# A change to a kernel

A Trainium2 kernel in raw Bass. Each change is traced through the code before it is run; then its result is given, and at the end why.

## The inputs

From the reference program:

~~~python
kernel_name = 'mk_seq_postln_d1_jaxref_r8_9f6494'
_drawn_inputs = setup_inputs
def setup_inputs(seed: int=0):
    np.random.seed(seed)
    _w = jnp.asarray
    def _L0_attn_setup():
        import jax, jax.numpy as jnp
        import numpy as np
        import math
        DIM = 128
        NUM_HEADS = 16
        HEAD_DIM = DIM // NUM_HEADS
        BATCH = 4
        SEQ = 512
        def _feature_map(x, R):
            x = x / math.sqrt(HEAD_DIM)
            proj = jnp.einsum('bhnd,dm->bhnm', x, R)
            sq_norm = jnp.sum(x * x, axis=-1, keepdims=True)
            return jnp.exp(proj - 0.5 * sq_norm)
        key = jax.random.key(seed)
        ks = jax.random.split(key, 10)
        s = 1.0 / math.sqrt(DIM)
        return {'x': jax.random.normal(ks[0], (BATCH, SEQ, DIM), dtype=jnp.float32), 'Wq': jax.random.normal(ks[1], (DIM, DIM), dtype=jnp.float32) * s, 'bq': jax.random.normal(ks[2], (DIM,), dtype=jnp.float32) * 0.01, 'Wk': jax.random.normal(ks[3], (DIM, DIM), dtype=jnp.float32) * s, 'bk': jax.random.normal(ks[4], (DIM,), dtype=jnp.float32) * 0.01, 'Wv': jax.random.normal(ks[5], (DIM, DIM), dtype=jnp.float32) * s, 'bv': jax.random.normal(ks[6], (DIM,), dtype=jnp.float32) * 0.01, 'Wo': jax.random.normal(ks[7], (DIM, DIM), dtype=jnp.float32) * s, 'bo': jax.random.normal(ks[8], (DIM,), dtype=jnp.float32) * 0.01, 'R': jax.random.normal(ks[9], (HEAD_DIM, HEAD_DIM), dtype=jnp.float32) * 0.4}
    _L0_attn_in = _L0_attn_setup()
    def _L0_ffn_setup():
        import jax, jax.numpy as jnp
        import numpy as np
        E, H, I, K = (8, 128, 256, 2)
        B, S = (4, 256)
        key = jax.random.key(seed)
        k1, k2, k3, k4 = jax.random.split(key, 4)
        x = jax.random.normal(k1, (B, S, H), dtype=jnp.float32)
        router_w = jax.random.uniform(k2, (E, H), dtype=jnp.float32, minval=-1.0, maxval=1.0) / np.sqrt(H).astype(np.float32)
        w13 = jax.random.normal(k3, (E, H, 2 * I), dtype=jnp.float32) * 0.02
        w2 = jax.random.normal(k4, (E, I, H), dtype=jnp.float32) * 0.02
        return {'x': x, 'router_w': router_w, 'w13': w13, 'w2': w2}
    _L0_ffn_in = _L0_ffn_setup()
    _d = {'L0_attn_x': _L0_attn_in['x'], 'L0_attn_Wq': _L0_attn_in['Wq'], 'L0_attn_bq': _L0_attn_in['bq'], 'L0_attn_Wk': _L0_attn_in['Wk'], 'L0_attn_bk': _L0_attn_in['bk'], 'L0_attn_Wv': _L0_attn_in['Wv'], 'L0_attn_bv': _L0_attn_in['bv'], 'L0_attn_Wo': _L0_attn_in['Wo'], 'L0_attn_bo': _L0_attn_in['bo'], 'L0_attn_R': _L0_attn_in['R'], 'L0_ffn_router_w': _L0_ffn_in['router_w'], 'L0_ffn_w13': _L0_ffn_in['w13'], 'L0_ffn_w2': _L0_ffn_in['w2']}
    _x0 = _d['L0_attn_x']
    _d['L0_attn_x'] = jax.random.normal(jax.random.fold_in(jax.random.key(seed), 1), (32, 256, 128), dtype=_x0.dtype)
    del _x0
    return _d
def setup_inputs(seed=0):
    import zlib
    import numpy as np
    out = dict(_drawn_inputs(seed))
    spreads = {}
    factors = {'L0_attn_bq': 8.0,
     'L0_attn_bk': 8.0,
     'L0_attn_bo': 8.0,
     'L0_ffn_router_w': 8.0,
     'L0_ffn_w13': 8.0,
     'L0_ffn_w2': 8.0}
    for name, (base, spread) in spreads.items():
        noise = np.random.default_rng([zlib.crc32(name.encode()), seed]).standard_normal(out[name].shape)
        drawn = base * np.exp(spread * noise) if base else spread * noise
        out[name] = jnp.asarray(drawn.astype(out[name].dtype))
    for name, factor in factors.items():
        out[name] = (out[name] * factor).astype(out[name].dtype)
    return out
~~~

## The kernel

This version passes the check below. Parts that the changes do not touch are left out, as marked.

~~~python
from contextlib import ExitStack
import numpy as np
import concourse.bass as bass
from concourse import mybir
ALU = mybir.AluOpType
ACT = mybir.ActivationFunctionType
F32 = mybir.dt.float32
F32R = mybir.dt.float32r
BF16 = mybir.dt.bfloat16
U32 = mybir.dt.uint32
I32 = mybir.dt.int32
AX_X = mybir.AxisListType.X
P = 128
DIM = 128
HEADS = 16
HEAD_DIM = DIM // HEADS
BATCHES, SEQ = 32, 256
TOKENS = BATCHES * SEQ
EXPERTS = 8
INNER = 256
TOP_K = 2
LN_EPS = 1e-5
GT = 4
GROUPS = TOKENS // (GT * P)
TILES = TOKENS // P
HALVES = 2
HALF_GROUPS = GROUPS // HALVES
CONSTANTS = 10
PAYLOAD = 4
ROW = DIM + PAYLOAD
CHOICES = TOP_K * TOKENS
HALF_CHOICES = CHOICES // HALVES
UNROLL = 12
BLOCKS = -(-(HALF_CHOICES // P + EXPERTS - 1) // UNROLL) * UNROLL
REGION = TOKENS // HALVES + P
HALF_ROWS = EXPERTS * REGION + UNROLL * P
FILLS = HALVES * (EXPERTS + UNROLL)
TURNS = HALVES * BLOCKS // UNROLL
LEAD = 4
Q, K, QR, KR = range(4)
HALF_PAIRS = HALF_GROUPS // 2
QUADS = HALF_GROUPS // 4
FIRST_PAIRS = TURNS // 2 + 1
def moe_kernel(nc, x, weights_fold, weights_rest, w13, w2, out):
    with ExitStack() as ctx:
        def sb(name, shape, dt=F32):
            return ctx.enter_context(nc.sbuf_tensor(name, shape, dt))
        def bank(name, shape, dt=F32):
            return ctx.enter_context(nc.psum_tensor(name, shape, dt))
        def sem(name):
            return ctx.enter_context(nc.semaphore(name))
        sorted_rows = nc.dram_tensor("sorted_rows", [HALVES * HALF_ROWS, ROW], F32, kind="Internal").ap()
        expert_out = nc.dram_tensor("expert_out", [CHOICES + FILLS * P, DIM], F32, kind="Internal").ap()
        fold_s = sb("fold_s", [P, 3 * DIM + 2])
        r_s, wq_s, wk_s = (fold_s[:, n * DIM:(n + 1) * DIM] for n in range(3))
        bq_s, bk_s = fold_s[:, 3 * DIM:3 * DIM + 1], fold_s[:, 3 * DIM + 1:3 * DIM + 2]
        rest_s = sb("rest_s", [P, 6 * DIM + EXPERTS])
        wvT_s, woT_s, bv_s, bo_s = (rest_s[:, n * DIM:(n + 1) * DIM] for n in range(2, 6))
        router_in = rest_s[:, 6 * DIM:6 * DIM + EXPERTS]
        router_s = sb("router_s", [P, EXPERTS])
# ... lines 61 to 67 left out
        blk_r = sb("blk_r", [P, P])
        proj_hi = sb("proj_hi", [P, 4, DIM], F32R)
        proj_lo = sb("proj_lo", [P, 4, DIM], F32R)
        bqr, bkr = sb("bqr", [P, 1]), sb("bkr", [P, 1])
        before = sb("before", [P, P], BF16)
        ones_b = sb("ones_b", [P, P], BF16)
        bo_split = sb("bo_split", [P, GT, DIM], BF16)
        bo_rest = sb("bo_rest", [P, 2, DIM])
# ... lines 76 to 150 left out
        def pair_in(b):
            return w13_s[:, 2 * b:2 * b + 2, :]
# ... lines 153 to 157 left out
        B = [bank(f"bank{n}", [P, 512]) for n in range(8)]
        fold_in, rest_in, xg_in = sem("fold_in"), sem("rest_in"), sem("xg_in")
# ... lines 160 to 168 left out
        c_pool, c_dve, c_pe, c_act = sem("c_pool"), sem("c_dve"), sem("c_pe"), sem("c_act")
# ... lines 170 to 186 left out
        def x_group(n):
            return x_all[:, n * GT:(n + 1) * GT, :].rearrange("p (h t) d -> p h t d", h=2)
        def live(g):
            return not isinstance(g, int) or 0 <= g < GROUPS
        def first(g):
            return isinstance(g, int) and g == 0
        def blocks_start(i):
            return isinstance(i, int) and i == GROUPS + 1
        def bc(ap, axis, shape):
            return ap.unsqueeze(axis).to_broadcast(shape)
        def constants_stand(eng):
            eng.wait_ge(c_dve, CONSTANTS)
        def known(eng, value):
            return value if isinstance(value, int) else eng.compute_val(value)
        def stage_a_turns(eng, turn):
            def straight(lo, hi, h):
                for i in range(lo, hi):
                    turn(i, h, i % 2)
            def pairs(lo, hi, h):
                with eng.Fori(lo, hi, 2) as i:
                    turn(i, h, lo % 2)
                    turn(i + 1, h, (lo + 1) % 2)
            straight(-1, 4, 0)
            pairs(4, HALF_GROUPS + 2, 0)
            straight(HALF_GROUPS + 2, HALF_GROUPS + 3, 0)
            pairs(HALF_GROUPS + 3, GROUPS - 1, 1)
            straight(GROUPS - 1, GROUPS + 3, 1)
        block = ctx.enter_context(nc.Block())
        @block.sync
        def _(sp):
            x_in_v = x_in[:, :, :].rearrange("p (h t) d -> p h t d", h=2)
            sp.dma_start(x_in_v, x_tok[0]).then_inc(xg_in, 16)
            sp.dma_start(fold_s[:, :], weights_fold).then_inc(fold_in, 16)
            sp.dma_start(rest_s[:, :], weights_rest).then_inc(rest_in, 16)
            sp.dma_start(w13_s[:, :, :], w13).then_inc(w13_in, 16)
            sp.wait_ge(pe_xT, 1)
# ... lines 223 to 230 left out
            def load_groups(lo, hi):
                with sp.Fori(lo, hi) as n:
                    group = x_tok[bass.ds(n, 1)].rearrange("n p h t d -> (n p) h t d")
                    constants_stand(sp)
                    sp.wait_ge(pe_xT, n)
                    sp.dma_start(x_in_v, group).then_inc(xg_in, 16)
            def fill(h):
                sp.wait_ge(fill_ready, h + 1)
                for s in scattered:
                    sp.wait_ge(s, (h + 1) * (16 * HALF_CHOICES // P // 2))
                starts = nc.values_load_multi_w_load_instructions(
                    fill_at[0:1, h, :], (mybir.EngineType.SP,), min_val=0, max_val=HALVES * HALF_ROWS - P,
                    skip_runtime_bounds_check_because="a region has a block's rows to spare")[1]
                for e in range(EXPERTS):
                    sp.dma_start(sorted_rows[bass.ds(starts[e], P), :], fill_rows[:, h * EXPERTS + e, :]
                                 ).then_inc(filled[h], 16)
# ... lines 247 to 256 left out
            def load_pair(b, g, again):
                if again is not None:
                    read = known(sp, again)
                    constants_stand(sp)
                    sp.wait_ge(f_add, read)
                src = pair[g] if isinstance(g, int) else \
                    pair[bass.ds(g, 1)].rearrange("n p h e -> (n p) h e")
                sp.dma_start(pair_in(b), src).then_inc(pair_loaded[b], 16)
# ... lines 265 to 304 left out
        def _(pool):
# ... lines 306 to 327 left out
            for h in range(HALVES):
                nc.gpsimd.iota(region_i[:, h, :], [[REGION, EXPERTS]], h * HALF_ROWS, 0)
                nc.gpsimd.iota(blk_row_i[:, h, :], [[P, BLOCKS]], h * HALF_ROWS, 0)
            nc.gpsimd.iota(blk_i[:, :], [[1, BLOCKS]], 0, 0).then_inc(c_pool, 1)
            nc.gpsimd.memset(fill_rows[:, :, :], 0.0).then_inc(c_pool, 1)
            pool.wait_ge(c_pool, 9)
            nc.gpsimd.tensor_copy(fill_rows[:, :, DIM:DIM + 1], fill_i[:, :].unsqueeze(2)).then_inc(fill_rows_ready, 1)
            def turn(i, h, par):
                c, d = i - 2, i - 3
                def scatter(t, k):
                    pool.indirect_dma_start(
                        out=sorted_rows[:, :],
                        out_offset=bass.IndirectOffsetOnAxis(
                            ap=slots[:, 1 - par, t, k:k + 1], axis=0),
                        in_=rows_now[:, 1 - par, t, :],
                        in_offset=None).then_inc(scattered[1 - par], 16)
                if live(c):
                    pool.wait_ge(dv_eps, c + 1)
                    nc.gpsimd.tensor_tensor(rstd[:, :], var_eps[:, :], minus_half[:, :], ALU.pow).then_inc(pl_rstd, 1)
                if live(d):
                    ready = known(pool, d + 1)
                    constants_stand(pool)
                    pool.wait_ge(dv_slot, ready)
                    pool.wait_ge(dv_pay, ready)
                    for t in range(GT):
                        scatter(t, 0)
                        scatter(t, 1)
            pool.wait_ge(c_dve, CONSTANTS)
            stage_a_turns(pool, turn)
            def inverse_std(b, g, again):
                if again is not None:
                    pool.wait_ge(f_fin, again)
                pool.wait_ge(f_eps, g + 1)
                nc.gpsimd.tensor_tensor(rstd2[:, b, :], var_eps2[:, b, :], minus_half[:, :],
                                        ALU.pow).then_inc(f_rstd, 1)
# ... lines 363 to 379 left out
            with pool.Fori(1, HALF_PAIRS) as m:
                store_turn(m + FIRST_PAIRS, m)
            store_turn(TURNS - 1)
            pool.wait_ge(f_fin, HALF_GROUPS)
            with pool.Fori(QUADS, 2 * QUADS) as q:
                for b in range(4):
                    inverse_std(b, 4 * q + b, 4 * q + b - 3)
        @block.scalar
        def _(act):
            act.wait_ge(rest_in, 16)
            nc.scalar.activation(proj_hi[:, Q:K + 1, :], rest_s[:, 0:2 * DIM].rearrange("p (n d) -> p n d", n=2),
                                 ACT.Copy).then_inc(c_act, 1)
            nc.scalar.activation(router_s[:, :], router_in, ACT.Copy, scale=2.0).then_inc(c_act, 1)
            act.wait_ge(c_pe, 2)
            nc.scalar.activation(proj_hi[:, QR, :], B[0][:, 0:P], ACT.Copy).then_inc(c_act, 1)
            nc.scalar.activation(proj_hi[:, KR, :], B[1][:, 0:P], ACT.Copy).then_inc(c_act, 1)
            nc.scalar.activation(bqr[:, :], B[0][:, P:P + 1], ACT.Copy).then_inc(c_act, 1)
            nc.scalar.activation(bkr[:, :], B[1][:, P:P + 1], ACT.Copy).then_inc(c_act, 1)
            act.wait_ge(c_act, 6)
            def round_weights(experts):
                for e in experts:
                    nc.scalar.activation(w13_hi[:, e, :], w13_s[:, e, :], ACT.Copy, scale=2.0).then_inc(w13_h, 1)
            def round_x(j, u):
                act.wait_ge(d_xT, j + 1)
                nc.scalar.activation(blk_xT_hi[:, u % 2, :], B[4 + u % 2][:, 0:P], ACT.Copy).then_inc(d_xTh, 1)
            def turn(i, h, par):
                n, a, b, c = i + 1, i, i - 1, i - 2
                if live(a):
                    act.wait_ge(pe_q, a + 1)
                    nc.scalar.activation(q_sq[:, :], B[1][:, :], ACT.Square, bias=bq_s[:, :]).then_inc(ac_sq, 1)
                if live(b):
                    act.wait_ge(pe_kT, b + 1)
                    nc.scalar.activation(k_tok[:, :, :], B[3][:, :].rearrange("p (t d) -> p t d", t=GT),
                                         ACT.Copy).then_inc(ac_kT, 1)
                if live(a):
                    act.wait_ge(ac_sq, 2 * a + 1)
                    nc.scalar.activation(q_sq_hi[:, :], q_sq[:, :], ACT.Copy).then_inc(ac_q2, 1)
                    act.wait_ge(pe_k, a + 1)
                    nc.scalar.activation(k_sq[:, :], B[2][:, :], ACT.Square, bias=bk_s[:, :]).then_inc(ac_sq, 1)
                    act.wait_ge(ac_sq, 2 * a + 2)
                    nc.scalar.activation(k_sq_hi[:, :], k_sq[:, :], ACT.Copy).then_inc(ac_k2, 1)
                if blocks_start(i):
                    round_x(0, 0)
                    round_x(1, 1)
                if live(c):
                    act.wait_ge(dv_shift, c + 1)
                    if not (isinstance(c, int) and c < 2):
                        act.wait_ge(scattered[par], (c - par) * (8 * TOP_K * GT))
                    for t in range(GT):
                        st = nc.scalar.activation(rows_now[:, par, t, 0:DIM], resid[:, t, :], ACT.Identity,
                                                  bias=shift[:, t:t + 1], scale=rstd[:, t:t + 1])
                    st.then_inc(ac_rows, 1)
                if live(a):
                    act.wait_ge(pe_fq, a + 1)
                    if not first(a):
                        act.wait_ge(pe_att, a)
                    nc.scalar.activation(q_feat[:, :], B[1][:, :], ACT.Exp, bias=bqr[:, :]).then_inc(ac_fq, 1)
                if live(n):
                    act.wait_ge(pe_xT, n + 1)
                    nc.scalar.activation(xT_hi[:, 1 - par, :], B[0][:, :], ACT.Copy)
                    nc.scalar.activation(xT[:, 1 - par, :], B[0][:, :], ACT.Copy).then_inc(ac_xT, 1)
                if live(c):
                    act.wait_ge(pe_x2T, c + 1)
                    nc.scalar.activation(x2T[:, :, :], B[6][:, :].rearrange("p (t d) -> p t d", t=GT),
                                         ACT.Copy).then_inc(ac_x2T, 1)
                if live(a):
                    act.wait_ge(pe_fk, a + 1)
                    nc.scalar.activation(k_feat[:, :], B[2][:, :], ACT.Exp, bias=bkr[:, :]).then_inc(ac_fk, 1)
                if live(b):
                    act.wait_ge(pe_attT, b + 1)
                    nc.scalar.activation(attnT[:, :, :], B[4][:, :].rearrange("p (t d) -> p t d", t=GT),
                                         ACT.Copy).then_inc(ac_attT, 1)
                if live(c):
                    act.wait_ge(dv_gap, c + 1)
                    nc.scalar.activation(exp8[:, :, :], gap8[:, :, :], ACT.Exp).then_inc(ac_exp8, 1)
                if isinstance(i, int) and 0 <= i < 4:
                    act.wait_ge(w13_in, 16)
                    round_weights(range(i * EXPERTS // 4, (i + 1) * EXPERTS // 4))
            stage_a_turns(act, turn)
            def silu(j, u):
                act.wait_ge(d_h, j + 1)
                nc.scalar.activation(silu_g[:, u % 2, :], B[u % 2][:, 0:INNER], ACT.Silu).then_inc(d_silu, 1)
            def hidden_out(j, u):
                act.wait_ge(d_hT, j + 1)
                nc.scalar.activation(hiddenT[:, u % 2, :], B[2 + u % 2][:, 0:INNER], ACT.Copy).then_inc(d_hTc, 1)
            out_v = out.rearrange("(n h) (p t) d -> n p h t d", n=GROUPS, h=2, t=2)
            def finish_tile(b, g, t):
                if t == 0:
# ... lines 468 to 478 left out
            def expert_turn(i, start, end, m=None, late=None):
                for u in range(UNROLL):
                    j = i * UNROLL + u
                    silu(j, u)
                    if not (end and u >= UNROLL - 2):
                        round_x(j + 2, u)
                    if not (start and u == 0):
                        hidden_out(j - 1, (u - 1) % 2)
                    if m is not None and u >= 8:
                        finish_tile(0, 2 * m, u - 8)
                    if late is not None and 3 <= u < 7:
                        finish_tile(1, late, u - 3)
# ... lines 491 to 503 left out
        def _(dve):
            dve.wait_ge(c_pool, 8)
            hm = head_mask[:, :, :].rearrange("p h d -> p (h d)")
            nc.vector.tensor_scalar(neg_half_sum[:, :], hm, -0.5 / HEAD_DIM, None, ALU.mult).then_inc(c_dve, 1)
            nc.vector.tensor_copy(iota_e[:, :], iota_ei[:, :]).then_inc(c_dve, 1)
            nc.vector.tensor_copy(tok2_f[:, :], tok2_i[:, :]).then_inc(c_dve, 1)
            nc.vector.tensor_copy(region_f[:, :, :], region_i[:, :, :]).then_inc(c_dve, 1)
            nc.vector.tensor_copy(blk_f[:, :], blk_i[:, :]).then_inc(c_dve, 1)
            nc.vector.tensor_copy(blk_row_f[:, :, :], blk_row_i[:, :, :]).then_inc(c_dve, 1)
            nc.vector.tensor_copy(place[:, 0, GT, :], region_i[:, 0, :]).then_inc(c_dve, 1)
            nc.vector.tensor_copy(place[:, HALF_GROUPS + 1, GT, :], region_i[:, 1, :]).then_inc(c_dve, 1)
            nc.vector.tensor_copy(kv_den[:, 0, DIM:DIM + HEADS], head_mask[:, :, 0]).then_inc(c_dve, 1)
            nc.vector.tensor_copy(kv_den[:, 1, DIM:DIM + HEADS], head_mask[:, :, 0]).then_inc(c_dve, 1)
            dve.wait_ge(fold_in, 16)
            nc.vector.scalar_tensor_tensor(blk_r[:, :], r_s[:, :], float(HEAD_DIM) ** -0.5, hm,
                                           ALU.mult, ALU.mult).then_inc(c_dve, 1)
            dve.wait_ge(rest_in, 16)
            nc.vector.tensor_copy(bo_split[0:1, :, :], bc(bo_s[0:1, :], 1, [1, GT, DIM])).then_inc(c_dve, 1)
            dve.wait_ge(c_dve, 12)
            nc.vector.tensor_tensor(bo_rest[0:1, 0, :], bo_s[0:1, :], bo_split[0:1, 0, :],
                                    ALU.subtract).then_inc(c_dve, 1)
            dve.wait_ge(c_dve, 13)
            nc.vector.tensor_copy(bo_split[32:33, :, :], bc(bo_rest[0:1, 0, :], 1, [1, GT, DIM])).then_inc(c_dve, 1)
            dve.wait_ge(c_dve, 14)
            nc.vector.tensor_copy(bo_rest[32:33, 0, :], bo_rest[0:1, 0, :]).then_inc(c_dve, 1)
            dve.wait_ge(c_dve, 15)
            nc.vector.tensor_tensor(bo_rest[32:33, 1, :], bo_rest[32:33, 0, :], bo_split[32:33, 0, :],
                                    ALU.subtract).then_inc(c_dve, 1)
            dve.wait_ge(c_dve, 16)
            nc.vector.tensor_copy(bo_split[64:65, :, :], bc(bo_rest[32:33, 1, :], 1, [1, GT, DIM])).then_inc(c_dve, 1)
            dve.wait_ge(c_act, 1)
            nc.vector.tensor_tensor(proj_lo[:, Q:K + 1, :], rest_s[:, 0:2 * DIM].rearrange("p (n d) -> p n d", n=2),
                                    proj_hi[:, Q:K + 1, :].bitcast(F32), ALU.subtract).then_inc(c_dve, 1)
            dve.wait_ge(c_act, 6)
            nc.vector.tensor_tensor(proj_lo[:, QR, :], B[0][:, 0:P], proj_hi[:, QR, :].bitcast(F32),
                                    ALU.subtract).then_inc(c_dve, 1)
            nc.vector.tensor_tensor(proj_lo[:, KR, :], B[1][:, 0:P], proj_hi[:, KR, :].bitcast(F32),
                                    ALU.subtract).then_inc(c_dve, 1)
            def xT_copy(j, u):
                dve.wait_ge(d_xTh, j + 1)
                nc.vector.tensor_tensor(blk_xT_lo[:, u % 2, :], B[4 + u % 2][:, 0:P],
                                        blk_xT_hi[:, u % 2, :].bitcast(F32), ALU.subtract).then_inc(d_xTc, 1)
            def turn(i, h, par):
                n, a, b, c, d = i + 1, i, i - 1, i - 2, i - 3
                if live(c):
                    dve.wait_ge(pe_wo, c + 1)
                    if isinstance(c, int) and c < 3:
                        dve.wait_ge(x_in_a, 16 * 3)
                    else:
                        dve.wait_ge(x_in_b, 16 * (GROUPS - 3))
                    nc.vector.tensor_tensor(resid[:, :, :], B[5][:, :].rearrange("p (t d) -> p t d", t=GT),
                                            x_all[:, bass.ds(c * GT, GT), :], ALU.add).then_inc(dv_res, 1)
# ... lines 556 to 570 left out
                if live(a):
                    dve.wait_ge(ac_q2, a + 1)
                    nc.vector.tensor_tensor(q_sq_lo[:, :], q_sq[:, :], q_sq_hi[:, :].bitcast(F32),
                                            ALU.subtract).then_inc(dv_q2, 1)
                if live(d):
                    dve.wait_ge(pe_place, d + 1)
# ... lines 577 to 646 left out
                if live(c):
# ... lines 648 to 657 left out
                    nc.vector.tensor_tensor(gap8[:, :, :], top8[:, :, :], top8[:, :, 0:1].to_broadcast([P, GT, 8]),
                                            ALU.subtract).then_inc(dv_gap, 1)
                    dve.wait_ge(dv_idx, c + 1)
                    nc.vector.tensor_tensor(
# ... lines 662 to 668 left out
                if isinstance(i, int) and 0 <= i < 4:
                    for e in range(i * EXPERTS // 4, (i + 1) * EXPERTS // 4):
                        dve.wait_ge(w13_h, e + 1)
                        nc.vector.scalar_tensor_tensor(w13_lo[:, e, :], w13_s[:, e, :], 2.0,
                                                       w13_hi[:, e, :].bitcast(F32),
                                                       ALU.mult, ALU.subtract).then_inc(w13_l, 1)
            def table_counts(h):
                n = 9 * h
                ends = place[:, (h + 1) * (HALF_GROUPS + 1) - 1, GT, :]
                nc.vector.tensor_copy(fill_at[:, h, :], ends).then_inc(fill_ready, 1)
                nc.vector.tensor_tensor(count_f[:, :], ends, region_f[:, h, :], ALU.subtract).then_inc(tb, 1)
                dve.wait_ge(tb, n + 1)
                nc.vector.tensor_scalar(count_i[:, :], count_f[:, :], float(P - 1), None, ALU.add).then_inc(tb, 1)
# ... lines 682 to 699 left out
                                        ALU.mult).then_inc(tb, 1)
                mine = slice(h * BLOCKS, (h + 1) * BLOCKS)
                nc.vector.tensor_reduce(blk_expert[:, mine], past[:, :, :], AX_X, ALU.add)
                dve.wait_ge(tb, n + 8)
                nc.vector.tensor_reduce(blk_skip[:, :], past_skip[:, :, :], AX_X, ALU.add).then_inc(tb, 1)
                dve.wait_ge(tb, n + 9)
                nc.vector.tensor_scalar(blk_expert_i[:, LEAD + h * BLOCKS:LEAD + (h + 1) * BLOCKS], blk_expert[:, mine], float(EXPERTS - 1), None, ALU.min)
                nc.vector.tensor_tensor(blk_row[:, mine], blk_skip[:, :], blk_row_f[:, h, :],
                                        ALU.add).then_inc(table_ready, 1)
            stage_a_turns(dve, turn)
            def gate_up(j, u):
                dve.wait_ge(d_silu, j + 1)
                nc.vector.tensor_tensor(hidden[:, u % 2, :], silu_g[:, u % 2, :], B[u % 2][:, INNER:2 * INNER],
                                        ALU.mult).then_inc(d_mul, 1)
            def weigh(j, u, again):
                dve.wait_ge(d_y, j + 1)
                if again is not None:
                    dve.wait_ge(blk_stored[u], again)
                nc.vector.scalar_tensor_tensor(blk_out[:, u, :], B[6 + u % 2][:, 0:DIM], blk_w[:, u:u + 1],
                                               blk_in[:, u, 0:DIM], ALU.mult, ALU.add).then_inc(d_yw, 1)
            def payload(i, part, start):
# ... lines 721 to 733 left out
                nc.vector.tensor_tensor(blk_w[:, s], w_diff[:, s], blk_in[:, s, DIM + 2],
                                        ALU.add).then_inc(d_pay, 1)
            def pair_sum(b, g, loads, half):
                if half == 0:
                    dve.wait_ge(pair_loaded[b], 16 * loads)
                pr = pair_in(b)[:, half, :].rearrange("p (t k d) -> p t k d", t=2, k=TOP_K)
                st = nc.vector.tensor_tensor(x_all[:, bass.ds(g * GT + 2 * half, 2), :],
                                             pr[:, :, 0, :], pr[:, :, 1, :], ALU.add)
                if half == 1:
                    st.then_inc(f_add, 1)
            def pair_stats(b, g, half):
                if half == 0:
                    added = known(dve, g + 1)
                    constants_stand(dve)
                    dve.wait_ge(f_add, added)
                mine = x_all[:, bass.ds(g * GT + 2 * half, 2), :]
                for t in range(2):
                    st = nc.vector.bn_stats(stats2[:, b, 2 * half + t, :], mine[:, t, :])
                if half == 1:
                    st.then_inc(f_stat, 1)
            def pair_var(b, g):
                measured = known(dve, g + 1)
                constants_stand(dve)
                dve.wait_ge(f_stat, measured)
                for t in range(GT):
                    st = nc.vector.bn_aggr(meanvar2[:, b, t, :], stats2[:, b, t, :])
                st.then_inc(f_mv, 1)
                dve.wait_ge(f_mv, g + 1)
                nc.vector.tensor_scalar(var_eps2[:, b, :], meanvar2[:, b, :, 1], LN_EPS, None,
                                        ALU.add).then_inc(f_eps, 1)
            def pair_shift(b, g):
                dve.wait_ge(f_rstd, g + 1)
                nc.vector.scalar_tensor_tensor(shift2[:, b, :], meanvar2[:, b, :, 0], -1.0, rstd2[:, b, :],
                                               ALU.mult, ALU.mult).then_inc(f_shift, 1)
            def expert_turn(i, start, end, m=None, late=None):
                for u in range(UNROLL):
                    j = i * UNROLL + u
                    gate_up(j, u)
                    if not (end and u >= UNROLL - 2):
                        xT_copy(j + 2, u)
                    if not (start and u < 2):
                        su = (u - 2) % UNROLL
                        again = None if (start or (u < 2 and isinstance(i, int) and i == 1)) else \
                            (16 * i if u >= 2 else 16 * (i - 1))
                        if su == 0:
                            dve.wait_ge(d_pay, 2 * i + 1)
                        elif su == UNROLL // 2:
                            dve.wait_ge(d_pay, 2 * i + 2)
                        weigh(j - 2, su, again)
                    if u == 1:
                        payload(i, 0, start)
                    if u == 1 + UNROLL // 2:
                        payload(i, 1, start)
                    if u == 3 and isinstance(i, int) and i == 1:
                        table_counts(1)
                    if u == 5 and isinstance(i, int) and i == 1:
                        table_blocks(1)
                    if m is not None:
                        g = 2 * m
                        if u in (0, 2):
                            pair_sum(0, g, m + 1, u // 2)
                        if u in (3, 4):
                            pair_stats(0, g, u - 3)
                        if u == 5:
                            pair_var(0, g)
                        if u in (6, 8):
                            pair_sum(1, g + 1, m + 1, u // 2 - 3)
                        if u in (9, 10):
                            pair_stats(1, g + 1, u - 9)
                        if u == 11:
                            pair_var(1, g + 1)
                        if u == 7:
                            pair_shift(0, g)
                    if late is not None and u == 2:
                        pair_shift(1, late)
            expert_turn(0, True, False)
            expert_turn(1, False, False)
            with dve.Fori(2, FIRST_PAIRS) as i:
                expert_turn(i, False, False)
            expert_turn(FIRST_PAIRS, False, False, 0)
            with dve.Fori(1, HALF_PAIRS) as m:
                expert_turn(m + FIRST_PAIRS, False, False, m, 2 * m - 1)
            expert_turn(TURNS - 1, False, True, None, HALF_GROUPS - 1)
            weigh(TURNS * UNROLL - 2, UNROLL - 2, 16 * (TURNS - 1))
            weigh(TURNS * UNROLL - 1, UNROLL - 1, 16 * (TURNS - 1))
            def quad_turn(q, start):
                for b in range(4):
                    g = 4 * q + b
                    for half in range(2):
                        pair_sum(b, g, HALF_PAIRS + q - QUADS + 1 if b < 2 else q - QUADS + 1, half)
                    for half in range(2):
                        pair_stats(b, g, half)
                    if not (start and b == 0):
                        pair_shift((b - 1) % 4, g - 1)
                    pair_var(b, g)
            quad_turn(QUADS, True)
            with dve.Fori(QUADS + 1, 2 * QUADS) as q:
                quad_turn(q, False)
            pair_shift(3, GROUPS - 1)
        @block.tensor
        def _(pe):
            pe.wait_ge(c_dve, 11)
            nc.tensor.matmul(B[0][:, 0:P], wq_s[:, :], blk_r[:, :], start=True, stop=True)
            nc.tensor.matmul(B[0][:, P:P + 1], blk_r[:, :], bq_s[:, :], start=True, stop=True).then_inc(c_pe, 1)
            nc.tensor.matmul(B[1][:, 0:P], wk_s[:, :], blk_r[:, :], start=True, stop=True)
            nc.tensor.matmul(B[1][:, P:P + 1], blk_r[:, :], bk_s[:, :], start=True, stop=True).then_inc(c_pe, 1)
            pe.wait_ge(c_act, 6)
            pe.wait_ge(c_dve, 20)
            def project(bank, par, which, stop=True):
                parts = [(proj_hi, xT_hi), (proj_lo, xT_hi), (proj_hi, xT_lo)]
                for p, (weights, moving) in enumerate(parts):
                    mm = nc.tensor.matmul(B[bank][:, :], weights[:, which, :], moving[:, par, :],
                                          start=(p == 0), stop=(stop and p == 2))
                return mm
            def experts_of(lo, count):
                return nc.values_load_multi_w_load_instructions(
                    blk_expert_i[0:1, bass.ds(lo + LEAD, count)], (mybir.EngineType.PE,),
                    min_val=0, max_val=EXPERTS - 1,
                    skip_runtime_bounds_check_because="the table holds a count of experts, at most the last")[1]
            def xT_blk(i, u, start):
                j = i * UNROLL + u
                pe.wait_ge(blk_loaded[u], 16 * (i + 1))
                if not start:
                    pe.wait_ge(d_xTc, j - 1)
                nc.tensor.transpose(B[4 + u % 2][:, 0:P], blk_in[:, u, 0:DIM], ident[:, :]).then_inc(d_xT, 1)
            def up(j, u, e, start):
                pe.wait_ge(d_xTc, j + 1)
                if not start:
                    pe.wait_ge(d_mul, j - 1)
                parts = [(blk_xT_hi, w13_hi), (blk_xT_hi, w13_lo), (blk_xT_lo, w13_hi)]
                for n, (rows, weights) in enumerate(parts):
                    mm = nc.tensor.matmul(B[u % 2][:, :], rows[:, u % 2, :],
                                          weights[:, bass.ds(e, 1), :].rearrange("p a i -> p (a i)"),
                                          start=(n == 0), stop=(n == 2))
                mm.then_inc(d_h, 1)
            first_experts = []
            def turn(i, h, par):
# ... lines 871 to 934 left out
                if blocks_start(i):
                    pe.wait_ge(dv_res, GROUPS)
                    xT_blk(0, 0, True)
                    xT_blk(0, 1, True)
# ... lines 939 to 950 left out
                if live(a):
# ... lines 952 to 954 left out
                    nc.tensor.matmul(B[2][:, :], neg_half_sum[:, :], k_sq_hi[:, :], start=False, stop=False)
                    nc.tensor.matmul(B[2][:, :], neg_half_sum[:, :], k_sq_lo[:, :], start=False, stop=True).then_inc(pe_fk, 1)
                if live(b):
                    pe.wait_ge(dv_att, b + 1)
# ... lines 959 to 962 left out
                    pe.wait_ge(ac_x2T, c + 1)
                    if not first(c):
                        pe.wait_ge(dv_both, c)
                    for t in range(GT):
                        mm = nc.tensor.matmul(B[7][:, t * EXPERTS:(t + 1) * EXPERTS], x2T[:, t, :], router_s[:, :],
                                              start=True, stop=True)
                    mm.then_inc(pe_logit, 1)
                if live(b):
                    pe.wait_ge(ac_attT, b + 1)
                    nc.tensor.matmul(B[5][:, :], ones_b[:, :], bo_split[:, :, :].rearrange("p t d -> p (t d)"),
                                     start=True, stop=False)
                    for t in range(GT):
                        mm = nc.tensor.matmul(B[5][:, t * P:(t + 1) * P], attnT[:, t, :], woT_s[:, :],
                                              start=False, stop=(t == GT - 1))
                    mm.then_inc(pe_wo, 1)
            stage_a_turns(pe, turn)
            def hidT(j, u, start):
                pe.wait_ge(d_mul, j + 1)
                if not start:
                    pe.wait_ge(d_hTc, j - 1)
                for c in range(2):
                    mm = nc.tensor.transpose(B[2 + u % 2][:, c * P:(c + 1) * P], hidden[:, u % 2, c * P:(c + 1) * P],
                                             ident[:, :])
                mm.then_inc(d_hT, 1)
            def down(j, u, e, start):
                pe.wait_ge(d_hTc, j + 1)
                if not start:
                    pe.wait_ge(d_yw, j - 1)
                for c in range(2):
                    mm = nc.tensor.matmul(B[6 + u % 2][:, 0:DIM], hiddenT[:, u % 2, c * P:(c + 1) * P],
                                          w2_s[:, bass.ds(e, 1), c, :].rearrange("p a d -> p (a d)"),
                                          start=(c == 0), stop=(c == 1))
                mm.then_inc(d_y, 1)
            def expert_turn(i, start, end):
                if start:
                    es = dict(zip(range(UNROLL), first_experts))
                else:
                    es = dict(zip(range(-LEAD, UNROLL), experts_of(i * UNROLL - LEAD, LEAD + UNROLL)))
                for u in range(UNROLL):
                    j = i * UNROLL + u
                    if not (start and u < 2):
                        up(j, u, es[u], False)
                    if u < UNROLL - 2:
                        xT_blk(i, u + 2, False)
                    elif not end:
                        xT_blk(i + 1, u + 2 - UNROLL, False)
                    if not (start and u == 0):
                        hidT(j - 1, u + 1, start and u < 3)
                    if not (start and u < 2):
                        down(j - 2, u, es[u - 2], start and u < 4)
# ... lines 1013 to 1025 left out
def kernel(**inputs):
# ... lines 1027 to 1047 left out
    for name, a in laid.items():
        a = _np.ascontiguousarray(a)
        arrays[f"in_{name}"] = a
        args.append(nc.dram_tensor(f"in_{name}", a.shape, _mybir.dt.from_np(a.dtype), kind="ExternalInput").ap())
    args.append(nc.dram_tensor("out_0", (BATCHES, SEQ, DIM), _mybir.dt.float32, kind="ExternalOutput").ap())
# ... lines 1053 to 1056 left out
~~~

## The check

Each version is built for the chip and then run in the instruction-level simulator with its race detector on. The run must end, and the outputs must be finite and agree with the reference within bounds. A version can fail by a data race, a semaphore race, a deadlock, NaN or inf, wrong values, a read of memory that it has not written, or a refusal by the build. The simulator fills memory that was never written with NaN and refuses most reads of bytes that still belong to an earlier tile.

## Change 1, to the kernel above

~~~diff
--- before.py
+++ after.py
@@ -206,7 +206,7 @@
                 with eng.Fori(lo, hi, 2) as i:
                     turn(i, h, lo % 2)
                     turn(i + 1, h, (lo + 1) % 2)
-            straight(-1, 4, 0)
+            straight(0, 4, 0)
             pairs(4, HALF_GROUPS + 2, 0)
             straight(HALF_GROUPS + 2, HALF_GROUPS + 3, 0)
             pairs(HALF_GROUPS + 3, GROUPS - 1, 1)
@@ -386,16 +386,6 @@
                     inverse_std(b, 4 * q + b, 4 * q + b - 3)
         @block.scalar
         def _(act):
-            act.wait_ge(rest_in, 16)
-            nc.scalar.activation(proj_hi[:, Q:K + 1, :], rest_s[:, 0:2 * DIM].rearrange("p (n d) -> p n d", n=2),
-                                 ACT.Copy).then_inc(c_act, 1)
-            nc.scalar.activation(router_s[:, :], router_in, ACT.Copy, scale=2.0).then_inc(c_act, 1)
-            act.wait_ge(c_pe, 2)
-            nc.scalar.activation(proj_hi[:, QR, :], B[0][:, 0:P], ACT.Copy).then_inc(c_act, 1)
-            nc.scalar.activation(proj_hi[:, KR, :], B[1][:, 0:P], ACT.Copy).then_inc(c_act, 1)
-            nc.scalar.activation(bqr[:, :], B[0][:, P:P + 1], ACT.Copy).then_inc(c_act, 1)
-            nc.scalar.activation(bkr[:, :], B[1][:, P:P + 1], ACT.Copy).then_inc(c_act, 1)
-            act.wait_ge(c_act, 6)
             def round_weights(experts):
                 for e in experts:
                     nc.scalar.activation(w13_hi[:, e, :], w13_s[:, e, :], ACT.Copy, scale=2.0).then_inc(w13_h, 1)
@@ -455,6 +445,17 @@
                 if isinstance(i, int) and 0 <= i < 4:
                     act.wait_ge(w13_in, 16)
                     round_weights(range(i * EXPERTS // 4, (i + 1) * EXPERTS // 4))
+            turn(-1, 0, 1)
+            act.wait_ge(rest_in, 16)
+            nc.scalar.activation(proj_hi[:, Q:K + 1, :], rest_s[:, 0:2 * DIM].rearrange("p (n d) -> p n d", n=2),
+                                 ACT.Copy).then_inc(c_act, 1)
+            nc.scalar.activation(router_s[:, :], router_in, ACT.Copy, scale=2.0).then_inc(c_act, 1)
+            act.wait_ge(c_pe, 2)
+            nc.scalar.activation(proj_hi[:, QR, :], B[4][:, 0:P], ACT.Copy).then_inc(c_act, 1)
+            nc.scalar.activation(proj_hi[:, KR, :], B[5][:, 0:P], ACT.Copy).then_inc(c_act, 1)
+            nc.scalar.activation(bqr[:, :], B[4][:, P:P + 1], ACT.Copy).then_inc(c_act, 1)
+            nc.scalar.activation(bkr[:, :], B[5][:, P:P + 1], ACT.Copy).then_inc(c_act, 1)
+            act.wait_ge(c_act, 6)
             stage_a_turns(act, turn)
             def silu(j, u):
                 act.wait_ge(d_h, j + 1)
@@ -517,28 +518,6 @@
             dve.wait_ge(fold_in, 16)
             nc.vector.scalar_tensor_tensor(blk_r[:, :], r_s[:, :], float(HEAD_DIM) ** -0.5, hm,
                                            ALU.mult, ALU.mult).then_inc(c_dve, 1)
-            dve.wait_ge(rest_in, 16)
-            nc.vector.tensor_copy(bo_split[0:1, :, :], bc(bo_s[0:1, :], 1, [1, GT, DIM])).then_inc(c_dve, 1)
-            dve.wait_ge(c_dve, 12)
-            nc.vector.tensor_tensor(bo_rest[0:1, 0, :], bo_s[0:1, :], bo_split[0:1, 0, :],
-                                    ALU.subtract).then_inc(c_dve, 1)
-            dve.wait_ge(c_dve, 13)
-            nc.vector.tensor_copy(bo_split[32:33, :, :], bc(bo_rest[0:1, 0, :], 1, [1, GT, DIM])).then_inc(c_dve, 1)
-            dve.wait_ge(c_dve, 14)
-            nc.vector.tensor_copy(bo_rest[32:33, 0, :], bo_rest[0:1, 0, :]).then_inc(c_dve, 1)
-            dve.wait_ge(c_dve, 15)
-            nc.vector.tensor_tensor(bo_rest[32:33, 1, :], bo_rest[32:33, 0, :], bo_split[32:33, 0, :],
-                                    ALU.subtract).then_inc(c_dve, 1)
-            dve.wait_ge(c_dve, 16)
-            nc.vector.tensor_copy(bo_split[64:65, :, :], bc(bo_rest[32:33, 1, :], 1, [1, GT, DIM])).then_inc(c_dve, 1)
-            dve.wait_ge(c_act, 1)
-            nc.vector.tensor_tensor(proj_lo[:, Q:K + 1, :], rest_s[:, 0:2 * DIM].rearrange("p (n d) -> p n d", n=2),
-                                    proj_hi[:, Q:K + 1, :].bitcast(F32), ALU.subtract).then_inc(c_dve, 1)
-            dve.wait_ge(c_act, 6)
-            nc.vector.tensor_tensor(proj_lo[:, QR, :], B[0][:, 0:P], proj_hi[:, QR, :].bitcast(F32),
-                                    ALU.subtract).then_inc(c_dve, 1)
-            nc.vector.tensor_tensor(proj_lo[:, KR, :], B[1][:, 0:P], proj_hi[:, KR, :].bitcast(F32),
-                                    ALU.subtract).then_inc(c_dve, 1)
             def xT_copy(j, u):
                 dve.wait_ge(d_xTh, j + 1)
                 nc.vector.tensor_tensor(blk_xT_lo[:, u % 2, :], B[4 + u % 2][:, 0:P],
@@ -706,6 +685,28 @@
                 nc.vector.tensor_scalar(blk_expert_i[:, LEAD + h * BLOCKS:LEAD + (h + 1) * BLOCKS], blk_expert[:, mine], float(EXPERTS - 1), None, ALU.min)
                 nc.vector.tensor_tensor(blk_row[:, mine], blk_skip[:, :], blk_row_f[:, h, :],
                                         ALU.add).then_inc(table_ready, 1)
+            turn(-1, 0, 1)
+            dve.wait_ge(c_act, 1)
+            nc.vector.tensor_tensor(proj_lo[:, Q:K + 1, :], rest_s[:, 0:2 * DIM].rearrange("p (n d) -> p n d", n=2),
+                                    proj_hi[:, Q:K + 1, :].bitcast(F32), ALU.subtract).then_inc(c_dve, 1)
+            dve.wait_ge(c_act, 6)
+            nc.vector.tensor_tensor(proj_lo[:, QR, :], B[4][:, 0:P], proj_hi[:, QR, :].bitcast(F32),
+                                    ALU.subtract).then_inc(c_dve, 1)
+            nc.vector.tensor_tensor(proj_lo[:, KR, :], B[5][:, 0:P], proj_hi[:, KR, :].bitcast(F32),
+                                    ALU.subtract).then_inc(c_dve, 1)
+            nc.vector.tensor_copy(bo_split[0:1, :, :], bc(bo_s[0:1, :], 1, [1, GT, DIM])).then_inc(c_dve, 4)
+            dve.wait_ge(c_dve, 15)
+            nc.vector.tensor_tensor(bo_rest[0:1, 0, :], bo_s[0:1, :], bo_split[0:1, 0, :],
+                                    ALU.subtract).then_inc(c_dve, 4)
+            dve.wait_ge(c_dve, 16)
+            nc.vector.tensor_copy(bo_split[32:33, :, :], bc(bo_rest[0:1, 0, :], 1, [1, GT, DIM])).then_inc(c_dve, 4)
+            dve.wait_ge(c_dve, 17)
+            nc.vector.tensor_copy(bo_rest[32:33, 0, :], bo_rest[0:1, 0, :]).then_inc(c_dve, 4)
+            dve.wait_ge(c_dve, 18)
+            nc.vector.tensor_tensor(bo_rest[32:33, 1, :], bo_rest[32:33, 0, :], bo_split[32:33, 0, :],
+                                    ALU.subtract).then_inc(c_dve, 4)
+            dve.wait_ge(c_dve, 19)
+            nc.vector.tensor_copy(bo_split[64:65, :, :], bc(bo_rest[32:33, 1, :], 1, [1, GT, DIM])).then_inc(c_dve, 4)
             stage_a_turns(dve, turn)
             def gate_up(j, u):
                 dve.wait_ge(d_silu, j + 1)
@@ -816,29 +817,22 @@
             expert_turn(TURNS - 1, False, True, None, HALF_GROUPS - 1)
             weigh(TURNS * UNROLL - 2, UNROLL - 2, 16 * (TURNS - 1))
             weigh(TURNS * UNROLL - 1, UNROLL - 1, 16 * (TURNS - 1))
-            def quad_turn(q, start):
-                for b in range(4):
-                    g = 4 * q + b
-                    for half in range(2):
-                        pair_sum(b, g, HALF_PAIRS + q - QUADS + 1 if b < 2 else q - QUADS + 1, half)
-                    for half in range(2):
-                        pair_stats(b, g, half)
-                    if not (start and b == 0):
-                        pair_shift((b - 1) % 4, g - 1)
-                    pair_var(b, g)
-            quad_turn(QUADS, True)
-            with dve.Fori(QUADS + 1, 2 * QUADS) as q:
-                quad_turn(q, False)
+            def sum_of(g):
+                b, q = g % 4, g // 4
+                for half in range(2):
+                    pair_sum(b, g, HALF_PAIRS + q - QUADS + 1 if b < 2 else q - QUADS + 1, half)
+            sum_of(HALF_GROUPS)
+            for g in range(HALF_GROUPS, GROUPS):
+                for half in range(2):
+                    pair_stats(g % 4, g, half)
+                if g + 1 < GROUPS:
+                    sum_of(g + 1)
+                if g > HALF_GROUPS:
+                    pair_shift((g - 1) % 4, g - 1)
+                pair_var(g % 4, g)
             pair_shift(3, GROUPS - 1)
         @block.tensor
         def _(pe):
-            pe.wait_ge(c_dve, 11)
-            nc.tensor.matmul(B[0][:, 0:P], wq_s[:, :], blk_r[:, :], start=True, stop=True)
-            nc.tensor.matmul(B[0][:, P:P + 1], blk_r[:, :], bq_s[:, :], start=True, stop=True).then_inc(c_pe, 1)
-            nc.tensor.matmul(B[1][:, 0:P], wk_s[:, :], blk_r[:, :], start=True, stop=True)
-            nc.tensor.matmul(B[1][:, P:P + 1], blk_r[:, :], bk_s[:, :], start=True, stop=True).then_inc(c_pe, 1)
-            pe.wait_ge(c_act, 6)
-            pe.wait_ge(c_dve, 20)
             def project(bank, par, which, stop=True):
                 parts = [(proj_hi, xT_hi), (proj_lo, xT_hi), (proj_hi, xT_lo)]
                 for p, (weights, moving) in enumerate(parts):
@@ -969,12 +963,23 @@
                     mm.then_inc(pe_logit, 1)
                 if live(b):
                     pe.wait_ge(ac_attT, b + 1)
+                    if first(b):
+                        pe.wait_ge(c_dve, 20)
                     nc.tensor.matmul(B[5][:, :], ones_b[:, :], bo_split[:, :, :].rearrange("p t d -> p (t d)"),
                                      start=True, stop=False)
                     for t in range(GT):
                         mm = nc.tensor.matmul(B[5][:, t * P:(t + 1) * P], attnT[:, t, :], woT_s[:, :],
                                               start=False, stop=(t == GT - 1))
                     mm.then_inc(pe_wo, 1)
+            pe.wait_ge(c_pool, 4)
+            turn(-1, 0, 1)
+            pe.wait_ge(c_dve, 11)
+            nc.tensor.matmul(B[4][:, 0:P], wq_s[:, :], blk_r[:, :], start=True, stop=True)
+            nc.tensor.matmul(B[4][:, P:P + 1], blk_r[:, :], bq_s[:, :], start=True, stop=True).then_inc(c_pe, 1)
+            nc.tensor.matmul(B[5][:, 0:P], wk_s[:, :], blk_r[:, :], start=True, stop=True)
+            nc.tensor.matmul(B[5][:, P:P + 1], blk_r[:, :], bk_s[:, :], start=True, stop=True).then_inc(c_pe, 1)
+            pe.wait_ge(c_act, 6)
+            pe.wait_ge(c_dve, 14)
             stage_a_turns(pe, turn)
             def hidT(j, u, start):
                 pe.wait_ge(d_mul, j + 1)
~~~

### Trace

1. The hunks, in order.
 - `straight(-1, 4, 0)` becomes `straight(0, 4, 0)` for all engines that call `stage_a_turns`.
 - ScalarE: the setup block (proj_hi, router_s, bqr, bkr, semaphores rest_in, c_pe, c_act) moves behind `turn(-1, 0, 1)` and reads B[4], B[5] instead of B[0], B[1].
 - VectorE: the bo_split/bo_rest chain and the three proj_lo writes move behind `turn(-1, 0, 1)`. The order is reversed, the waits are renumbered, and the six chain instructions now carry `then_inc(c_dve, 4)`. The wait on rest_in goes.
 - VectorE tail: `quad_turn` and its Fori become a Python loop with `sum_of(g + 1)` moved up (x_all, pair_in, f_add, f_stat, f_mv, f_eps, f_shift).
 - TensorE: the four setup matmuls move behind `turn(-1, 0, 1)` into B[4], B[5]. `wait_ge(c_pool, 4)` is new, `wait_ge(c_dve, 20)` becomes 14, and a wait for 20 stands in `if first(b)`.

2. Is turn -1 lost for the pool? At i=-1 its c is -3 and d is -4, so both `live` tests fail and nothing was issued there. ScalarE, VectorE and TensorE each call `turn(-1, 0, 1)` themselves. The parity 1 equals -1 % 2 in Python, so the slots are unchanged: ScalarE writes xT_hi[:, 0] through `1 - par`.

3. Do B[4] and B[5] collide with turn work? TensorE fills them after c_dve 11. ScalarE reads after `act.wait_ge(c_pe, 2)`, which is after both pairs. VectorE reads after `dve.wait_ge(c_act, 6)`, after ScalarE's six instructions. TensorE goes on only after c_act 6 and c_dve 14, the last being the KR read of B[5]. No two engines are in one of these banks together, and later writes follow the reads. On operand legality, ScalarE and VectorE may both read fp32 PSUM, and each VectorE subtract has one PSUM input.

4. Does B[0] with the x transposes of turn -1 meet the old setup use? The setup no longer touches B[0], so the early transposes meet no setup data. The guard for ident is now `pe.wait_ge(c_pool, 4)`. The pool lines that write ident are left out, so whether the fourth increment covers it cannot be read here.

5. Is rest_s safe on VectorE without `dve.wait_ge(rest_in, 16)`? ScalarE waits for rest_in 16 before the instruction that raises c_act to 1, and VectorE waits for `c_act` 1 before both proj_lo and the bo_s copy. That chain covers the DMA. fold_s is covered by c_dve 11, because blk_r is issued behind `dve.wait_ge(fold_in, 16)`.

6. Count c_dve by hand. The ten constants give 10, which is CONSTANTS. blk_r gives 11. The moved proj_lo instructions give 12, 13 and 14. TensorE's wait for 14 therefore means the three proj_lo writes are complete, since VectorE is a strict FIFO and these come in that order. The count closes for proj_lo.

7. Continue with the chain, each step adding 4.
 - `bo_split[0:1]` copy: 14 to 18.
 - `dve.wait_ge(c_dve, 15)`: at 14 it is not met, at 18 it is. The subtract into `bo_rest[0:1, 0, :]` is ordered behind the copy.
 - That subtract will raise 18 to 22.
 - `dve.wait_ge(c_dve, 16)`: already met at 18, before the subtract completes. The next instruction reads `bo_rest[0:1, 0, :]` for `bo_split[32:33]`.
 
 Does anything else order this read? No wait or other instruction lies between them on the queue. The Trainium skill, on VectorE's DRAIN, states that it does not make a same-engine read-after-write safe and that a semaphore or an intervening op is needed. So the RAW pair on bo_rest is unordered.

8. The later waits. `wait_ge(c_dve, 17)` is also met at 18, and so is 18. Thus `bo_rest[32:33, 0]` is written and read by the next subtract with waits that the first copy alone meets. The wait for 19 needs 22, which the first subtract gives, so the last copy need not wait for the write of `bo_rest[32:33, 1]`. Four dependent pairs are exposed in a row.

9. TensorE: `if first(b): pe.wait_ge(c_dve, 20)`. Values run 18, 22, 26, 30, 34, 38. The wait is met at 22, when only bo_split row 0 is sure; rows 32 and 64 come with 26 and 38. The matmul reads all of bo_split, so here a cross-engine pair is unordered as well. By timing TensorE arrives much later, in turn 1, yet nothing in the counts orders it.

10. Could the step of 4 itself be refused by the builder? The Trainium skill lists compute semaphores as incrementing by 1 among its key constraints, but the printed code shows no check of the builder for it. This stays a lesser possibility. Could it be a semaphore race instead? All c_dve increments come from one in-order engine, so each wait is met by a definite increment, merely too early.

11. Does the excess hurt other c_dve waits? `constants_stand` waits for 10 and TensorE's earlier waits are 11 and 14; larger later values leave them met as before. No hang arises.

12. VectorE tail. First trip: sum_of(HALF_GROUPS)=sum_of(32/2=8), as GROUPS is 16. With g=8: stats 8, sum 9, no shift, var 8. Middle g=11: stats 11, sum 12, shift 10, var 11. Here sum 12 uses b=0, and its load needs f_add of an earlier group, already given. Last g=15: stats, no sum, shift 14, var 15, then `pair_shift(3, 15)`. pair_stats(g) waits f_add g+1, given by sum_of(g). pair_shift(g-1) needs f_rstd g, whose f_eps came from the previous trip. The counts keep their order, and x_all of group g+1 is a separate slice from group g. No cycle is seen there; finish_tile is partly left out.

13. Weighing. The moved banks, the shifted turn and the tail hold on the printed lines. The chain of step 7 fails at the first trip on every schedule that the waits describe: `wait_ge(c_dve, 16)` is satisfied by the copy before it, and the read of `bo_rest[0:1, 0, :]` is unordered with its write. The race detector should meet this in setup, before any output value. Builder refusal of an increment of 4 ranks second.

Verdict before the run: it fails with a data race (chance of passing: 4 in 100).

### Result

The version failed with a data race.

~~~text
RaceCondition: Single-core race (core 0)
READ(bo_rest) without proper synchronization with prior op WRITE(bo_rest) which is DVE instruction #17, but this READ is only synchronized with DVE instructions through #16.
Prior Instruction I-3068 : DVE TensorTensor out=[dt.float32@bo_rest_set:[[256, 1], [1, 128]]] in=[dt.float32@rest_s_set+640:[[776, 1], [1, 128]], dt.bfloat16@bo_split_set:[[512, 1], [1, 128]]] op=AluOpType.subtract  update:S[c_dve]+=4
Current Instruction I-3070 : DVE TensorCopy out=[dt.bfloat16@bo_split_set+16384:[[512, 1], [1, 512]]] in=[dt.float32@bo_rest_set:[[256, 1], [0, 4], [1, 128]]]  update:S[c_dve]+=4
~~~

## Trying a fix

Step 7 found it: I-3068 is the subtract raising `c_dve` from 18 to 22; I-3070 reads `bo_rest` after a wait for 16, met by the copy, #16, not the subtract, #17. Unit increments make 15 to 20 count one instruction each, also curing steps 8 and 9.

~~~diff
--- before.py
+++ after.py
@@ -695,17 +695,17 @@
             nc.vector.tensor_tensor(proj_lo[:, KR, :], B[5][:, 0:P], proj_hi[:, KR, :].bitcast(F32),
                                     ALU.subtract).then_inc(c_dve, 1)
-            nc.vector.tensor_copy(bo_split[0:1, :, :], bc(bo_s[0:1, :], 1, [1, GT, DIM])).then_inc(c_dve, 4)
+            nc.vector.tensor_copy(bo_split[0:1, :, :], bc(bo_s[0:1, :], 1, [1, GT, DIM])).then_inc(c_dve, 1)
             dve.wait_ge(c_dve, 15)
             nc.vector.tensor_tensor(bo_rest[0:1, 0, :], bo_s[0:1, :], bo_split[0:1, 0, :],
-                                    ALU.subtract).then_inc(c_dve, 4)
+                                    ALU.subtract).then_inc(c_dve, 1)
             dve.wait_ge(c_dve, 16)
-            nc.vector.tensor_copy(bo_split[32:33, :, :], bc(bo_rest[0:1, 0, :], 1, [1, GT, DIM])).then_inc(c_dve, 4)
+            nc.vector.tensor_copy(bo_split[32:33, :, :], bc(bo_rest[0:1, 0, :], 1, [1, GT, DIM])).then_inc(c_dve, 1)
             dve.wait_ge(c_dve, 17)
-            nc.vector.tensor_copy(bo_rest[32:33, 0, :], bo_rest[0:1, 0, :]).then_inc(c_dve, 4)
+            nc.vector.tensor_copy(bo_rest[32:33, 0, :], bo_rest[0:1, 0, :]).then_inc(c_dve, 1)
             dve.wait_ge(c_dve, 18)
             nc.vector.tensor_tensor(bo_rest[32:33, 1, :], bo_rest[32:33, 0, :], bo_split[32:33, 0, :],
-                                    ALU.subtract).then_inc(c_dve, 4)
+                                    ALU.subtract).then_inc(c_dve, 1)
             dve.wait_ge(c_dve, 19)
-            nc.vector.tensor_copy(bo_split[64:65, :, :], bc(bo_rest[32:33, 1, :], 1, [1, GT, DIM])).then_inc(c_dve, 4)
+            nc.vector.tensor_copy(bo_split[64:65, :, :], bc(bo_rest[32:33, 1, :], 1, [1, GT, DIM])).then_inc(c_dve, 1)
             stage_a_turns(dve, turn)
             def gate_up(j, u):
~~~

After the three `proj_lo` writes `c_dve` stands at 14, and the chain takes it to 15, 16, 17, 18, 19 and 20. Each wait then needs the instruction just before it, and the wait for 20 on TensorE needs the last copy, so no wait is left unmet. The remaining risk lies in left-out lines: whether `c_pool` 4 covers `ident`, and whether the moved tail or banks hide a second fault. The printed counts favour a pass. Chance of passing: 90 in 100.

The patched version passed the check.

The pass confirms that unit increments order the bias chain, and it shows no second fault. It does not prove each moved hunk alone, and the patched version was not run on a chip. The patch cures the fault. The moves, the banks and the new tail all stay, so only the increments of 4 are given up. The forecast's doubt over `ident` rested on left-out lines.

## Why change 1 failed

A wait orders a read only if its count cannot be reached before the writer completes. Before the change, the chain's unit increments met waits for 12 to 16, each needing its direct predecessor. The Trainium skill on VectorE's DRAIN says that it does not make a same-engine read-after-write safe. With increments of 4, four readers in the chain stood behind a wait that an instruction before their direct producer could meet, so a chip could round stale data into `bo_split` (not run).

The trace in hindsight. Steps 6 and 7 decided it. Step 7's "No wait or other instruction lies between them" is false in its wording: `dve.wait_ge(c_dve, 16)` stands between them, but it is already met.

Step 8 is false in "Four dependent pairs are exposed in a row". With 18 guaranteed by the wait for 15, then 22 by the wait for 19, the waits leave five dependent pairs unordered. Three are between neighbours on the queue: subtract to the `bo_split[32:33]` copy, `bo_rest[32:33, 0]` to its subtract, and `bo_rest[32:33, 1]` to the last copy. Two have one instruction between them: the first subtract to the `bo_rest[32:33, 0]` copy, and the `bo_split[32:33]` copy to the second subtract.

Step 9 is right that `c_dve` alone releases TensorE at 22 instead of 38, but its "nothing in the counts orders it" goes too far. `pe.wait_ge(dv_att, b + 1)` stands before that wait in the same turn. If VectorE raises `dv_att` in its turns, behind the chain in its FIFO, that wait likely covers `bo_split`; the line that raises it is left out. No message shows a fault there, and in the patched version 20 is the chain's final value.

Step 10's doubt about a refusal is settled: the failing version was built and simulated. In step 12, "32/2=8" is a slip: `HALF_GROUPS` is 16 // 2 = 8. Step 4 rested on left-out lines for `ident`; step 12 partly on `finish_tile` and on the calls of `load_pair`, which are left out too.

To carry over. When instructions of a semaphore-ordered chain are moved or their increments changed, recompute the running value after each one and check that every wait that alone orders a pair exceeds the highest value that can be reached before the producer completes, on the same engine too.
